# Edge attention: one-hot lane masks moved to the Scalar engine, key loads paired, and gathers unrolled to read the index table directly

A Trainium2 kernel in raw Bass, reviewed for correctness before it was run.

## The reference

~~~python
import numpy as np
import jax
import jax.numpy as jnp
def _softmax(x, axis=-1):
    return jax.nn.softmax(x, axis=axis)
def _gelu(x):
    return jax.nn.gelu(x, approximate=True)
def _silu(x):
    return jax.nn.silu(x)
def _sigmoid(x):
    return jax.nn.sigmoid(x)
def _layernorm(x, axis=-1, eps=1e-05):
    m = jnp.mean(x, axis=axis, keepdims=True)
    v = jnp.var(x, axis=axis, keepdims=True)
    return (x - m) / jnp.sqrt(v + eps)
def _scatter_add(tgt, idx, src, axis=0):
    return tgt.at[idx].add(src)
def _segment_sum(src, seg, n):
    return jax.ops.segment_sum(src, seg, n)
kernel_name = 'mk_gnn_preln_d2_gnn_r16_51bd5f'
def setup_inputs(seed: int=0):
    np.random.seed(seed)
    _w = jnp.asarray
    def _rec_inputs():
        import jax
        import jax.numpy as jnp
        _gk = jax.random.key(seed)
        x = -0.0005121 + 1.001 * jax.random.normal(jax.random.fold_in(_gk, 1), (6250, 128), jnp.float32)
        src = jax.random.randint(jax.random.fold_in(_gk, 2), (100000,), 0, 6250, jnp.int32)
        dst = jnp.minimum((6250 * jax.random.uniform(jax.random.fold_in(_gk, 3), (100000,)) ** 2.0).astype(jnp.int32), 99999)
        _o = jnp.argsort(dst, stable=True)
        src = src[_o]
        dst = dst[_o]
        return (x, src, dst)
    x, src, dst = _rec_inputs()
    def _L0_gnn_setup():
        import jax, jax.numpy as jnp
        import numpy as np
        N = 25000
        E = 25000
        D = 128
        H = 3
        NEG_SLOPE = 0.2
        BN_EPS = 1e-05
        def _gatv2(x, edge_index, Wl, bl, Wr, br, att, bias):
            n = x.shape[0]
            h, d = att.shape
            loops = jnp.arange(n)
            src = jnp.concatenate([edge_index[0], loops])
            dst = jnp.concatenate([edge_index[1], loops])
            xl = (x @ Wl + bl).reshape(n, h, d)
            xr = (x @ Wr + br).reshape(n, h, d)
            e = jax.nn.leaky_relu(xl[src] + xr[dst], NEG_SLOPE)
            score = jnp.einsum('ehd,hd->eh', e, att)
            m = jax.ops.segment_max(score, dst, num_segments=n)
            ex = jnp.exp(score - m[dst])
            denom = jax.ops.segment_sum(ex, dst, num_segments=n)
            alpha = ex / denom[dst]
            out = jax.ops.segment_sum(alpha[:, :, None] * xl[src], dst, num_segments=n)
            return out.reshape(n, h * d) + bias
        def _batchnorm(x, gamma, beta):
            mu = jnp.mean(x, axis=0)
            var = jnp.var(x, axis=0)
            return gamma * (x - mu) * jax.lax.rsqrt(var + BN_EPS) + beta
        key = jax.random.key(seed)
        ks = iter(jax.random.split(key, 32))
        s = 0.1
        p = {}
        p['x'] = jax.random.normal(next(ks), (N, D), jnp.float32)
        p['edge_index'] = jax.random.randint(next(ks), (2, E), 0, N, jnp.int64)
        for i in (1, 2):
            p[f'Wl{i}'] = s * jax.random.normal(next(ks), (D, H * D), jnp.float32)
            p[f'bl{i}'] = jnp.zeros((H * D,), jnp.float32)
            p[f'Wr{i}'] = s * jax.random.normal(next(ks), (D, H * D), jnp.float32)
            p[f'br{i}'] = jnp.zeros((H * D,), jnp.float32)
            p[f'att{i}'] = s * jax.random.normal(next(ks), (H, D), jnp.float32)
            p[f'bc{i}'] = jnp.zeros((H * D,), jnp.float32)
            p[f'g{i}'] = jnp.ones((D,), jnp.float32)
            p[f'be{i}'] = jnp.zeros((D,), jnp.float32)
        p['W1'] = s * jax.random.normal(next(ks), (H * D, D), jnp.float32)
        p['b1'] = jnp.zeros((D,), jnp.float32)
        p['W2'] = s * jax.random.normal(next(ks), (2 * H * D, D), jnp.float32)
        p['b2'] = jnp.zeros((D,), jnp.float32)
        return p
    _L0_gnn_all = _L0_gnn_setup()
    _L0_gnn_in = {k: v for k, v in _L0_gnn_all.items() if k in ('Wl1', 'bl1', 'Wr1', 'br1', 'att1', 'bc1', 'g1', 'be1', 'Wl2', 'bl2', 'Wr2', 'br2', 'att2', 'bc2', 'g2', 'be2', 'W1', 'b1', 'W2', 'b2')}
    del _L0_gnn_all
    def _L1_gnn_setup():
        import jax, jax.numpy as jnp
        import numpy as np
        N_NODES = 3125
        N_EDGES = 50000
        D_MODEL = 128
        N_HEAD = 8
        key = jax.random.key(seed)
        k1, k2, k3, k4, k5 = jax.random.split(key, 5)
        scale = 1.0 / np.sqrt(D_MODEL)
        return {'embeds': jax.random.normal(k1, (N_NODES, D_MODEL), dtype=jnp.float32), 'edge_index': jax.random.randint(k2, (2, N_EDGES), 0, N_NODES, dtype=jnp.int64), 'qTrans': jax.random.normal(k3, (D_MODEL, D_MODEL), dtype=jnp.float32) * scale, 'kTrans': jax.random.normal(k4, (D_MODEL, D_MODEL), dtype=jnp.float32) * scale, 'vTrans': jax.random.normal(k5, (D_MODEL, D_MODEL), dtype=jnp.float32) * scale, 'ln_scale': jnp.ones((D_MODEL,), dtype=jnp.float32), 'ln_bias': jnp.zeros((D_MODEL,), dtype=jnp.float32)}
    _L1_gnn_all = _L1_gnn_setup()
    _L1_gnn_in = {k: v for k, v in _L1_gnn_all.items() if k in ('qTrans', 'kTrans', 'vTrans', 'ln_scale', 'ln_bias')}
    del _L1_gnn_all
    return {'x': x, 'src': src, 'dst': dst, 'L0_gnn_Wl1': _L0_gnn_in['Wl1'], 'L0_gnn_bl1': _L0_gnn_in['bl1'], 'L0_gnn_Wr1': _L0_gnn_in['Wr1'], 'L0_gnn_br1': _L0_gnn_in['br1'], 'L0_gnn_att1': _L0_gnn_in['att1'], 'L0_gnn_bc1': _L0_gnn_in['bc1'], 'L0_gnn_g1': _L0_gnn_in['g1'], 'L0_gnn_be1': _L0_gnn_in['be1'], 'L0_gnn_Wl2': _L0_gnn_in['Wl2'], 'L0_gnn_bl2': _L0_gnn_in['bl2'], 'L0_gnn_Wr2': _L0_gnn_in['Wr2'], 'L0_gnn_br2': _L0_gnn_in['br2'], 'L0_gnn_att2': _L0_gnn_in['att2'], 'L0_gnn_bc2': _L0_gnn_in['bc2'], 'L0_gnn_g2': _L0_gnn_in['g2'], 'L0_gnn_be2': _L0_gnn_in['be2'], 'L0_gnn_W1': _L0_gnn_in['W1'], 'L0_gnn_b1': _L0_gnn_in['b1'], 'L0_gnn_W2': _L0_gnn_in['W2'], 'L0_gnn_b2': _L0_gnn_in['b2'], 'L1_gnn_qTrans': _L1_gnn_in['qTrans'], 'L1_gnn_kTrans': _L1_gnn_in['kTrans'], 'L1_gnn_vTrans': _L1_gnn_in['vTrans'], 'L1_gnn_ln_scale': _L1_gnn_in['ln_scale'], 'L1_gnn_ln_bias': _L1_gnn_in['ln_bias']}
def reference(x, src, dst, L0_gnn_Wl1, L0_gnn_bl1, L0_gnn_Wr1, L0_gnn_br1, L0_gnn_att1, L0_gnn_bc1, L0_gnn_g1, L0_gnn_be1, L0_gnn_Wl2, L0_gnn_bl2, L0_gnn_Wr2, L0_gnn_br2, L0_gnn_att2, L0_gnn_bc2, L0_gnn_g2, L0_gnn_be2, L0_gnn_W1, L0_gnn_b1, L0_gnn_W2, L0_gnn_b2, L1_gnn_qTrans, L1_gnn_kTrans, L1_gnn_vTrans, L1_gnn_ln_scale, L1_gnn_ln_bias):
    import jax
    import jax.numpy as jnp
    def _L0_gnn_ref(x, edge_index, Wl1, bl1, Wr1, br1, att1, bc1, g1, be1, Wl2, bl2, Wr2, br2, att2, bc2, g2, be2, W1, b1, W2, b2):
        import jax, jax.numpy as jnp
        import numpy as np
        N = 25000
        E = 25000
        D = 128
        H = 3
        NEG_SLOPE = 0.2
        BN_EPS = 1e-05
        def _gatv2(x, edge_index, Wl, bl, Wr, br, att, bias):
            n = x.shape[0]
            h, d = att.shape
            loops = jnp.arange(n)
            src = jnp.concatenate([edge_index[0], loops])
            dst = jnp.concatenate([edge_index[1], loops])
            xl = (x @ Wl + bl).reshape(n, h, d)
            xr = (x @ Wr + br).reshape(n, h, d)
            e = jax.nn.leaky_relu(xl[src] + xr[dst], NEG_SLOPE)
            score = jnp.einsum('ehd,hd->eh', e, att)
            m = jax.ops.segment_max(score, dst, num_segments=n)
            ex = jnp.exp(score - m[dst])
            denom = jax.ops.segment_sum(ex, dst, num_segments=n)
            alpha = ex / denom[dst]
            out = jax.ops.segment_sum(alpha[:, :, None] * xl[src], dst, num_segments=n)
            return out.reshape(n, h * d) + bias
        def _batchnorm(x, gamma, beta):
            mu = jnp.mean(x, axis=0)
            var = jnp.var(x, axis=0)
            return gamma * (x - mu) * jax.lax.rsqrt(var + BN_EPS) + beta
        x_in = _gatv2(x, edge_index, Wl1, bl1, Wr1, br1, att1, bc1)
        h = _batchnorm(x_in @ W1 + b1, g1, be1)
        h = jax.nn.relu(h)
        h2 = _gatv2(h, edge_index, Wl2, bl2, Wr2, br2, att2, bc2)
        out = jnp.concatenate([h2, x_in], axis=1) @ W2 + b2
        out = _batchnorm(out, g2, be2)
        return jax.nn.relu(out)
    def _L1_gnn_ref(embeds, edge_index, qTrans, kTrans, vTrans, ln_scale, ln_bias):
        import jax, jax.numpy as jnp
        import numpy as np
        N_NODES = 3125
        N_EDGES = 50000
        D_MODEL = 128
        N_HEAD = 8
        rows = edge_index[0]
        cols = edge_index[1]
        n, d = embeds.shape
        e = rows.shape[0]
        h = N_HEAD
        hd = d // h
        rowEmbeds = embeds[rows]
        colEmbeds = embeds[cols]
        q = (rowEmbeds @ qTrans).reshape(e, h, hd)
        k = (colEmbeds @ kTrans).reshape(e, h, hd)
        v = (colEmbeds @ vTrans).reshape(e, h, hd)
        att = jnp.einsum('ehd,ehd->eh', q, k)
        att = jnp.clip(att, -10.0, 10.0)
        expAtt = jnp.exp(att)
        attNorm = jax.ops.segment_sum(expAtt, rows, num_segments=n)[rows]
        att = expAtt / (attNorm + 1e-08)
        resEdges = (att[:, :, None] * v).reshape(e, d)
        res = jax.ops.segment_sum(resEdges, rows, num_segments=n)
        res = res + embeds
        mu = jnp.mean(res, axis=-1, keepdims=True)
        var = jnp.var(res, axis=-1, keepdims=True)
        out = (res - mu) * jax.lax.rsqrt(var + 1e-06) * ln_scale + ln_bias
        return out
    edge_index = jnp.stack([src, dst])
    h = jnp.maximum(_layernorm(x, axis=-1), 0.0)
    x = x + _L0_gnn_ref(h, edge_index, L0_gnn_Wl1, L0_gnn_bl1, L0_gnn_Wr1, L0_gnn_br1, L0_gnn_att1, L0_gnn_bc1, L0_gnn_g1, L0_gnn_be1, L0_gnn_Wl2, L0_gnn_bl2, L0_gnn_Wr2, L0_gnn_br2, L0_gnn_att2, L0_gnn_bc2, L0_gnn_g2, L0_gnn_be2, L0_gnn_W1, L0_gnn_b1, L0_gnn_W2, L0_gnn_b2)
    h = jnp.maximum(_layernorm(x, axis=-1), 0.0)
    x = x + _L1_gnn_ref(h, edge_index, L1_gnn_qTrans, L1_gnn_kTrans, L1_gnn_vTrans, L1_gnn_ln_scale, L1_gnn_ln_bias)
    return x
_drawn_inputs = setup_inputs
def setup_inputs(seed=0):
    import zlib
    import numpy as np
    out = dict(_drawn_inputs(seed))
    spreads = {'L0_gnn_bl1': (0.0, 0.39),
     'L0_gnn_br1': (0.0, 0.342),
     'L0_gnn_bc1': (0.0, 0.8),
     'L0_gnn_g1': (1.0, 0.2),
     'L0_gnn_be1': (0.0, 0.1),
     'L0_gnn_bl2': (0.0, 0.581),
     'L0_gnn_br2': (0.0, 0.531),
     'L0_gnn_bc2': (0.0, 0.8),
     'L0_gnn_g2': (1.0, 0.2),
     'L0_gnn_be2': (0.0, 0.1),
     'L0_gnn_b1': (0.0, 0.8),
     'L0_gnn_b2': (0.0, 0.8),
     'L1_gnn_ln_scale': (1.0, 0.2),
     'L1_gnn_ln_bias': (0.0, 0.1)}
    factors = {}
    for name, (base, spread) in spreads.items():
        noise = np.random.default_rng([zlib.crc32(name.encode()), seed]).standard_normal(out[name].shape)
        drawn = base * np.exp(spread * noise) if base else spread * noise
        out[name] = jnp.asarray(drawn.astype(out[name].dtype))
    for name, factor in factors.items():
        out[name] = (out[name] * factor).astype(out[name].dtype)
    return out
~~~

## The kernel before

This version passed the check below.

Parts that the change does not touch are left out, as marked.

~~~python
from contextlib import ExitStack
import concourse.bass as bass
from concourse import mybir
F32 = mybir.dt.float32
BF16 = mybir.dt.bfloat16
F16 = mybir.dt.float16
I32 = mybir.dt.int32
ALU = mybir.AluOpType
ACT = mybir.ActivationFunctionType
AX_X = mybir.AxisListType.X
PE, DVE = mybir.EngineType.PE, mybir.EngineType.DVE
ds = bass.ds
P = 128
N, D = 6250, 128
E = 100000
H = 3
HD = H * D
DW = D + 2
HE = H * DW
NB = -(-N // P)
NPAD = NB * P
TAIL = N - (NB - 1) * P
EC = 125
COLS = E // EC
CU = 8
RROWS = COLS // CU
DEEP = 16
MOVE = 8
PAD_KEY = 16384
SLOTROW = 1024
TG = SLOTROW // P
TILES = P * TG
SLOTS = TILES * P
G = 4
GS = 2
GROUPS = -(-((E + N + NB * (GS * P - 1)) // (GS * P)) // 16) * 16
T_DST = GROUPS * GS
CT = 16
CG = CT // GS
CROW = CT + 1
CR = H * CROW
SPARE = NB * HE
MIDDLE = T_DST * P // 2
T_SRC = -(-((E + NB * (P - 1)) // P) // (2 * G)) * 2 * G
assert max(T_DST, T_SRC) <= TILES and GROUPS <= 512
BLOCK_BITS = 6
assert NB <= 1 << BLOCK_BITS and G * BLOCK_BITS <= 24 and TILES % G == 0
LH = 8
KV = 2 * D
VW = D + LH
BIG = 3.0e38
SLOPE = 0.2
NODE_W = max((NB + 1) * HE, 2 * NPAD + NB * VW)
WORK_W = 14200
# ... lines 55 to 99 left out
class Core:
    def __init__(self, nc, ctx):
        self.nc, self.ctx = nc, ctx
        def sb(name, shape, dt):
            return ctx.enter_context(nc.sbuf_tensor(name, shape, dt))
# ... lines 105 to 128 left out
        self.psum = ctx.enter_context(nc.psum_tensor("bank", [P, 8 * 512], F32))
        self.bank = [self.psum[:, i * 512:(i + 1) * 512] for i in range(8)]
        def dram(name, shape, dt):
            return nc.dram_tensor(name, shape, dt, kind="Internal").ap()
# ... lines 133 to 143 left out
    def sem(self, name):
        s = self.nc.alloc_semaphore(name)
        self.passing.append(s)
        return s
    def gather_sem(self, name):
        return self.ctx.enter_context(self.nc.semaphore(name))
    def recycle(self):
# ... lines 151 to 155 left out
        for s in self.passing:
            self.nc.release_semaphore(s)
        self.passing = []
def constants(k, io, by_src):
# ... lines 160 to 165 left out
    with nc.Block() as block:
        @block.gpsimd
        def _(pool):
            nc.gpsimd.iota(row_i, pattern=[[1, P]], base=0, channel_multiplier=0).then_inc(made, 1)
            nc.gpsimd.iota(part_i, pattern=[[1, 1]], base=0, channel_multiplier=1).then_inc(made, 1)
# ... lines 171 to 195 left out
def sort_by_dst(k, io, beside):
    nc = k.nc
    cut = Carver(k.node)
    HALF = CU // 2
# ... lines 200 to 207 left out
    CLASSES = 2 * HALF
# ... lines 209 to 216 left out
    W = HALF * NB
# ... lines 218 to 235 left out
    with nc.Block() as block:
        @block.sync
        def _(sp):
            for name in ("dst", "src"):
                sp.dma_start(raw[name], io[name].rearrange("(r e) -> r e", r=RROWS)).then_inc(loaded, 16)
            sp.wait_ge(lo_ready, 1)
            sp.dma_start(k.lo_edge.rearrange("(r e) -> r e", r=RROWS), lo_b).then_inc(stored, 16)
            sp.wait_ge(stored, 16)
        @block.vector
        def _(dve):
# ... lines 246 to 251 left out
            nc.vector.tensor_copy(lo_b.rearrange("p (c e) -> p c e", e=P)[:, :, 0:EC],
                                  lo_i.rearrange("p (c e) -> p c e", e=EC)).then_inc(lo_ready, 1)
            for n, name in enumerate(("dst", "src")):
                for half in range(2):
# ... lines 256 to 280 left out
    HU = 8
# ... lines 282 to 364 left out
    R = CU
    with nc.Block() as block:
# ... lines 367 to 383 left out
        def _(act):
            def round_table(j, s):
                h = R * j + s
                if later(h, 2):
                    act.wait_ge(looked, h - 1)
                else:
                    act.wait_ge(inited, s + 1)
                nc.scalar.copy(coarse[s % 2], run[s % 2]).then_inc(coarse_set, 1)
            def keep_rows(j, s):
                h = R * j + s
                act.wait_ge(matched, h + 1)
                if later(h, 2):
                    act.wait_ge(looked, h - 1)
                nc.scalar.copy(oh_lo[s % 2].rearrange("p u m -> p (u m)"), flip[s % 2]).then_inc(lo_set, 1)
            def mark_earlier(j, s):
                h = R * j + s
                act.wait_ge(matched, h + 1)
                if later(h, 2):
                    act.wait_ge(looked, h - 1)
                nc.scalar.activation(earlier[s % 2], match[s % 2], ACT.Relu).then_inc(earlier_set, 1)
            pipeline(act, halves, [(1, round_table), (1, keep_rows), (1, mark_earlier)], R)
            beside.on_scalar(act, multiplied, halves)
# ... lines 406 to 410 left out
        def _(pe):
# ... lines 412 to 448 left out
            def count_earlier(j, s):
                h = R * j + s
                pe.wait_ge(earlier_set, h + 1)
                for u in range(HALF):
                    last = nc.tensor.matmul(look[s % 2][:, u * NB:(u + 1) * NB], earlier[s % 2][0:EC, u * P:(u + 1) * P],
                                            hi3[s % 2][:, u, :], start=False, stop=True, skip_group_check=True)
                last.then_inc(looked, 1)
            pipeline(pe, halves, [(1, flip_keys), (1, match_keys), (0, update), (0, look_up), (0, count_earlier)], R)
            beside.on_tensor(pe)
# ... lines 458 to 461 left out
        def _(dve):
            def high_rows(j, s):
                h = R * j + s
                if later(h, 2):
                    dve.wait_ge(looked, h - 1)
                    dve.wait_ge(multiplied, h - 1)
                one_hot_rows(hi3[s % 2], hi, snapped(dve, HALF * h), NB).then_inc(hi_set, 1)
            def key_columns(j, s):
                h = R * j + s
                if later(h, 4):
                    dve.wait_ge(looked, h - 3)
                dve.wait_ge(bc_ready[s // 2], 16 * j + 16)
                part = lo_bc[s // 2][:, s % 2 * HALF * P:(s % 2 + 1) * HALF * P]
                nc.vector.tensor_scalar(oh_loT[s % 4], part, k.part_f[:, 0:1], None, ALU.is_equal).then_inc(ohT_ready, 1)
            def split_table(j, s):
                h = R * j + s
                dve.wait_ge(coarse_set, h + 1)
                if later(h, 2):
                    dve.wait_ge(looked, h - 1)
                nc.vector.tensor_tensor(fine[s % 2], run[s % 2], coarse[s % 2], ALU.subtract).then_inc(fine_set, 1)
            def read_table(j, s):
                h = R * j + s
                dve.wait_ge(looked, h + 1)
                if later(h, 2):
                    dve.wait_ge(ranked, h - 1)
# ... lines 487 to 499 left out
        @block.gpsimd
        def _(pool):
            for b in range(NB):
                n = P if b < NB - 1 else TAIL
                pool.indirect_dma_start(k.rec_d, bass.IndirectOffsetOnAxis(ap=self_pos[0:n, b:b + 1], axis=0),
                                        self_rec[0:n, b, :], None).then_inc(scattered, 16)
            records.write(pool, ranked)
            pool.wait_ge(scattered, 16 * NB)
class Records:
    def __init__(self, k, pay):
        self.k, self.pay = k, pay
        self.pos = k.gather_col[0:EC, 0:COLS]
        self.written = [k.gather_sem(f"r_written{s}") for s in range(DEEP)]
    def write(self, pool, ranked):
        k = self.k
        for c in range(COLS):
            n, turn = c % DEEP, c // DEEP
            if c % 4 == 0:
                pool.wait_ge(ranked, c // 4 + 1)
                pool.nop(nofuse=True)
            if turn:
                pool.wait_ge(self.written[n], 16 * turn)
                pool.nop(nofuse=True)
            pool.indirect_dma_start(k.rec_d, bass.IndirectOffsetOnAxis(ap=self.pos[:, c:c + 1], axis=0),
                                    self.pay[:, c, :], None).then_inc(self.written[n], 16)
        for n in range(DEEP):
            pool.wait_ge(self.written[n], 16 * (COLS // DEEP))
def block_tiles(k, do, total, tot_i, tiles_f, tend, tbase, blk_f, blk_i, junk, whole=1):
    nc = k.nc
# ... lines 529 to 539 left out
class SortBySrc:
# ... lines 541 to 570 left out
    def one_hot(self, act, n, b, out, **sums):
        nc, k, away = self.k.nc, self.k, self.away[n % 2]
        nc.scalar.activation(away, self.hi, ACT.Abs, scale=-1.0, bias=k.iota_f[0:EC, b:b + 1]).then_inc(self.away_ready, 1)
        act.wait_ge(self.away_ready, n + 1)
        return nc.scalar.activation(out, away, ACT.Relu, scale=-1.0, bias=k.ones[0:EC, 0:1], **sums)
# ... lines 576 to 627 left out
    def permute(self):
# ... lines 629 to 710 left out
        def on_scalar(act):
            def scale(j, s, c):
                act.wait_ge(lane_set, c + 1)
                if later(c, MOVE) and s % 2 == 0:
# ... lines 715 to 728 left out
        return on_vector, on_scalar, on_tensor, on_sync
def slot_tables(k, rec, block_dram, gathered, key, tag):
    nc = k.nc
    cut = Carver(k.wide)
# ... lines 733 to 748 left out
    with nc.Block() as block:
        @block.sync
        def _(sp):
# ... lines 752 to 755 left out
            sp.dma_start(edge_i[0:P - 1, 2:4], rec_rows[1:P, 0, :]).then_inc(loaded, 16)
            sp.wait_ge(lo_ready, 1)
            sp.dma_start(k.lo_slot.rearrange("(p s) -> p s", p=P), lo_b).then_inc(stored, 16)
            sp.wait_ge(gates_set, 1)
# ... lines 760 to 766 left out
        def _(dve):
# ... lines 768 to 772 left out
            nc.vector.tensor_copy(lo_f, lo_i).then_inc(rows_ready, 1)
            nc.vector.tensor_copy(lo_b, lo_i).then_inc(lo_ready, 1)
            do(nc.vector.tensor_copy(block_f, block_i))
            do(nc.vector.tensor_copy(of_group, block_f.rearrange("o (g u) -> o g u", u=GS)[:, 0:GROUPS, 0]))
# ... lines 777 to 780 left out
            nc.vector.tensor_tensor(stay[:, 1:GROUPS], of_group[:, 1:GROUPS], of_group[:, 0:GROUPS - 1],
                                    ALU.is_equal).then_inc(stay_set, 1)
            do(nc.vector.tensor_scalar(k.from_col[:, :], of_group, float(HE), None, ALU.mult))
            do(nc.vector.tensor_scalar(at, of_group, float(-NB), float(HE), ALU.add, ALU.mult))
# ... lines 785 to 820 left out
        def _(pe):
# ... lines 822 to 828 left out
            pe.wait_ge(stay_set, 1)
            nc.tensor.matmul(k.bank[4][:, 0:GROUPS], k.ones[0:1, :], stay, start=True, stop=True).then_inc(spread, 1)
def block_words(k, engine, word, n):
    return k.nc.values_load_multi_w_load_instructions(
# ... lines 833 to 861 left out
def norm_parts(k, work, x, rows, scratch, load, tag):
# ... lines 863 to 875 left out
    def on_scalar(act):
# ... lines 877 to 881 left out
        def relu(j, s):
            if reused(j):
                act.wait_ge(turned[s], j)
            nc.scalar.activation(stage[s], rows[:, ds((2 * j + s) * P, P)], ACT.Relu).then_inc(staged[s], 1)
        pipeline(act, NB, [(0, relu)])
    def on_tensor(pe):
# ... lines 888 to 911 left out
def table_parts(k, gathered_w, local_ws, gather_w, local_w, table, local, bias_rows, att, tag, relu=None):
# ... lines 913 to 924 left out
    def on_sync(sp):
# ... lines 926 to 936 left out
        if att is not None:
            sp.dma_start(att_bc, att.rearrange("h d -> (h d)").partition_broadcast(P)).then_inc(loaded, 16)
        def store(j, s):
            sp.wait_ge(copied[s], j + 1)
# ... lines 941 to 955 left out
    def on_scalar(act):
        def take(j, s):
# ... lines 958 to 962 left out
            else:
                nc.scalar.activation(stage[s], rows, ACT.Relu, bias=relu[1], scale=relu[0]).then_inc(staged[s], 1)
        def copy(j, s):
            act.wait_ge(done[s], j + 1)
# ... lines 967 to 970 left out
    def on_vector(dve):
# ... lines 972 to 983 left out
        def keep(j, s):
            dve.wait_ge(done[s], j + 1)
            to = local[:, ds((2 * j + s) * local_w, local_w)]
            if bias_rows:
                nc.vector.tensor_tensor(to, k.bank[2 + s][:, 0:local_w], bias[0], ALU.add).then_inc(kept[s], 1)
            else:
                nc.vector.tensor_copy(to, k.bank[2 + s][:, 0:local_w]).then_inc(kept[s], 1)
# ... lines 991 to 999 left out
def gat_edges(k, att, tag):
    nc = k.nc
    groups, U = GROUPS, 2 * CG
    V = 4
    W = GS * HE
# ... lines 1005 to 1041 left out
    with nc.Block() as block:
        @block.gpsimd
        def _(pool):
            def gather(j, s):
                g = U * j + s
                pool.wait_ge(index_set[s // CG], 16 * j + 16)
                if reused(j):
                    pool.wait_ge(summed, g - U + 1)
                pool.nop(nofuse=True)
                for u in range(GS):
                    at = s * W + u * HE
                    n = s % CG * GS + u
                    pool.indirect_dma_start(ring[:, at:at + HE], None, k.xl,
                                            bass.IndirectOffsetOnAxis(ap=index[s // CG][:, n:n + 1], axis=0)
                                            ).then_inc(gathered[s], 16)
            pipeline(pool, groups, [(0, gather)], U)
        @block.sync
        def _(sp):
# ... lines 1060 to 1062 left out
            def load_index(j, s):
                if s % CG:
                    return
                if reused(j):
                    for n in range(s, s + CG):
                        sp.wait_ge(gathered[n], 16 * GS * j)
                        sp.nop(nofuse=True)
                sp.dma_start(index[s // CG], k.gather_col[:, ds(chunk(j, s) * CT, CT)]).then_inc(index_set[s // CG], 16)
            def load_keys(j, s):
                if s % 2:
                    return
                g = U * j + s
                if later(g, 4):
                    sp.wait_ge(picked, CG * j + s // 2 - 1)
                    sp.nop(nofuse=True)
                sp.dma_start(lo_bc[s // 2 % 2], k.lo_slot[ds(g * (GS * P), 2 * GS * P)].partition_broadcast(P)
                             ).then_inc(lo_ready[s // 2 % 2], 16)
            def load_gates(j, s):
                if s % CG:
# ... lines 1082 to 1095 left out
        def _(pe):
            def look(j, s):
                g = U * j + s
                if s % 2 == 0:
                    pe.wait_ge(picked, CG * j + s // 2 + 1)
                if later(g, 2):
                    pe.wait_ge(added, g - 1)
# ... lines 1103 to 1105 left out
                for u in range(GS):
                    c = (s % 2 * GS + u) * P
                    last = nc.tensor.matmul(pair[s % 2][:, u, 0:HE], pick[s // 2 % 2][:, c:c + P],
                                            k.node[:, ds(columns[0], HE)], start=True, stop=True)
                last.then_inc(looked, 1)
            def sums(j, s):
                g = U * j + s
# ... lines 1113 to 1145 left out
            def turn_back(j, s):
# ... lines 1147 to 1150 left out
                if later(c):
                    pe.wait_ge(weights, c)
                pe.nop(nofuse=True)
                nc.tensor.transpose(cols_in, ex, k.ident[0:CR, 0:CR])
                nc.tensor.matmul(fade_in, k.ones[0:1, :], fade, start=True, stop=True).then_inc(back, 1)
            pipeline(pe, groups, [(-2, turn), (2, look), (-2, turn_ends), (-12, sums), (-2, turn_carry), (-3, turn_back)], U)
        @block.scalar
        def _(act):
# ... lines 1159 to 1168 left out
            def weight(j, s):
                act.wait_ge(weights, chunk(j, s) + 1)
                for u in range(GS):
                    for h in range(H - 1 if s % 2 == 0 else H):
# ... lines 1173 to 1175 left out
            def reduce(j, s):
                g = U * j + s
                c = chunk(j, s)
                act.wait_ge(weighed, g + 1)
                if s % CG == 0:
                    if later(c, 2):
# ... lines 1182 to 1192 left out
        def _(dve):
# ... lines 1194 to 1207 left out
            do(nc.vector.memset(by_head(att_w)[:, :, D + 1:D + 2], -SLOPE))
            def picks(j, s):
                if s % 2:
                    return
                g = U * j + s
                dve.wait_ge(lo_ready[s // 2 % 2], 16 * (4 * j + s // 4) + 16)
                if later(g, 4):
                    dve.wait_ge(looked, g - 2)
                nc.vector.tensor_scalar(pick[s // 2 % 2], lo_bc[s // 2 % 2], k.part_f[:, 0:1], None, ALU.is_equal
                                        ).then_inc(picked, 1)
            def first_lane(j, s):
                if s % CG:
                    return
                dve.wait_ge(picked, CG * j + s // 2 + 1)
                nc.vector.tensor_copy(first[s // CG], pick[s // 2 % 2][:, 0:1]).then_inc(lane_set, 1)
            def add(j, s):
                g = U * j + s
                dve.wait_ge(gathered[s], 16 * GS * j + 16 * GS)
                dve.wait_ge(looked, g + 1)
                if later(g, V):
                    dve.wait_ge(reduced, g - V + 1)
                nc.vector.tensor_tensor(z[s % V].rearrange("p (u e) -> p u e", u=GS), pair[s % 2][:, :, 0:HE],
                                        ring[:, s * W:(s + 1) * W].rearrange("p (u e) -> p u e", u=GS), ALU.add
                                        ).then_inc(added, 1)
            def weigh(j, s):
                g = U * j + s
                dve.wait_ge(added, g + 1)
                zu = z[s % V].rearrange("p (u e) -> p u e", u=GS)
                nc.vector.scalar_tensor_tensor(out=zu, in0=zu, scalar=0.0, in1=att_w.unsqueeze(1).to_broadcast([P, GS, HE]),
                                               op0=ALU.max, op1=ALU.mult).then_inc(weighed, 1)
            def places(j, s):
                g = U * j + s
                if later(g, 2):
                    dve.wait_ge(summed, g - 1)
                key_rows(k, place[s % 2], k.lo_col, g * GS, GS).then_inc(placed, 1)
            def weight(j, s):
                if s % 2:
                    return
                dve.wait_ge(weights, chunk(j, s) + 1)
                rows = ring4[:, s * GS:(s + 1) * GS, H - 1, :]
                nc.vector.tensor_tensor(rows[:, :, 0:D], rows[:, :, 0:D], rows[:, :, D:D + 1].to_broadcast([P, GS, D]),
# ... lines 1249 to 1329 left out
            def spread_weights(j, s):
# ... lines 1331 to 1334 left out
                rows = ring4[:, n * CT:(n + 1) * CT, :, D]
                nc.vector.tensor_copy(rows, cols_in.rearrange("p (h t) -> p t h", t=CROW)[:, 0:CT, :]).then_inc(weights, 1)
                dve.wait_ge(lane_set, c + 1)
                nc.vector.tensor_scalar(fade_col[n], fade_in, -1.0, first[n], ALU.add, ALU.mult).then_inc(dimmed, 1)
# ... lines 1339 to 1348 left out
def node_layer(k, row_biases, mats, outs, tag):
    nc = k.nc
    cut = Carver(k.work)
    M = len(mats)
# ... lines 1353 to 1363 left out
    with nc.Block() as block:
        @block.sync
        def _(sp):
            for b, v in zip(bias, row_biases):
                sp.dma_start(b, v.partition_broadcast(P)).then_inc(loaded, 16)
            for m, v in enumerate(mats):
                sp.dma_start(w[:, m * HD:(m + 1) * HD].rearrange("p (h n) -> p h n", h=H),
# ... lines 1371 to 1431 left out
def batch_norm(k, y, gamma, beta, scale, shift, tag, early=None):
    nc = k.nc
    cut = Carver(k.work[:, 0:400])
    CH = 250
# ... lines 1436 to 1438 left out
    with nc.Block() as block:
# ... lines 1440 to 1447 left out
        def _(act):
            act.wait_ge(var_set, 1)
            nc.scalar.activation(scale, scale, ACT.Sqrt).then_inc(rooted, 1)
        @block.vector
        def _(dve):
# ... lines 1453 to 1459 left out
            do(nc.vector.bn_aggr(agg, stats))
            nc.vector.tensor_scalar(scale, agg[:, 1:2], 1e-5, None, ALU.add).then_inc(var_set, 1)
            dve.wait_ge(rooted, 1)
            do(nc.vector.reciprocal(scale, scale))
# ... lines 1464 to 1472 left out
def gat_layer(k, io, n, relu=None):
# ... lines 1474 to 1478 left out
    gat_edges(k, layer_weights(io, n)["att"], n)
def residual_tables(k, io, scale, shift, x_loaded, h, q_area):
    nc = k.nc
    cut = Carver(k.work)
# ... lines 1483 to 1494 left out
    with nc.Block() as block:
        @block.sync
        def _(sp):
            for c, v in ((0, io["L1_gnn_kTrans"]), (D, io["L1_gnn_vTrans"]), (KV, io["L1_gnn_qTrans"])):
                sp.dma_start(w[:, c:c + D], v).then_inc(weights, 16)
            sp.dma_start(last_bias, io["L1_gnn_ln_bias"].partition_broadcast(P)).then_inc(bias_ready, 16)
            for b in range(NB):
                sp.wait_ge(copied, b + 1)
# ... lines 1503 to 1506 left out
        def _(act):
            for b in range(NB):
                if b >= 4:
                    act.wait_ge(turned, b - 3)
                nc.scalar.activation(stage[b % 4], k.y2[:, at(b)], ACT.Relu, bias=shift, scale=scale).then_inc(staged, 1)
            act.wait_ge(var_set, 1)
            nc.scalar.activation(rstd, rstd, ACT.Sqrt).then_inc(rooted, 1)
            act.wait_ge(shifted, 1)
            for t in range(NB + 3):
                if t < NB:
                    nc.scalar.activation(h[:, at(t)], k.y2[:, at(t)], ACT.Relu, bias=offset[:, t:t + 1],
                                         scale=rstd[:, t:t + 1]).then_inc(normed, 1)
                b = t - 3
                if b >= 0:
# ... lines 1521 to 1525 left out
        def _(pe):
            for b in range(NB):
# ... lines 1528 to 1530 left out
                nc.tensor.transpose(k.bank[b % 4][:, 0:P], stage[b % 4], k.ident[:, :]).then_inc(turned, 1)
            pe.wait_ge(weights, 48)
            for t in range(NB + 2):
                if t < NB:
# ... lines 1535 to 1545 left out
                    nc.tensor.matmul(k.bank[5 + b % 3][:, 0:D], k.hT[:, at(b)], w[:, KV:KV + D], start=True,
                                     stop=True).then_inc(done, 1)
        @block.vector
        def _(dve):
            do = Order(dve, order)
            dve.wait_ge(x_loaded, 32)
            for t in range(NB + 2):
                if t < NB:
                    dve.wait_ge(turned, t + 1)
                    nc.vector.tensor_tensor(k.y2[:, at(t)], k.bank[t % 4][:, 0:P], k.hT[:, at(t)], ALU.add).then_inc(kept, 1)
                if 0 <= t - 1 < NB:
                    dve.wait_ge(kept, t)
                    nc.vector.bn_stats(stats[:, 6 * (t - 1):6 * t], k.y2[:, at(t - 1)]).then_inc(measured, 1)
                if 0 <= t - 2:
                    dve.wait_ge(measured, t - 1)
                    nc.vector.bn_aggr(agg[:, 2 * (t - 2):2 * (t - 1)], stats[:, 6 * (t - 2):6 * (t - 1)]).then_inc(merged, 1)
            dve.wait_ge(merged, NB)
            nc.vector.tensor_scalar(rstd, agg3[:, :, 1], 1e-5, None, ALU.add).then_inc(var_set, 1)
            dve.wait_ge(rooted, 1)
            do(nc.vector.reciprocal(rstd, rstd))
            nc.vector.scalar_tensor_tensor(out=offset, in0=agg3[:, :, 0], scalar=-1.0, in1=rstd, op0=ALU.mult,
                                           op1=ALU.mult).then_inc(shifted, 1)
            dve.wait_ge(bias_ready, 16)
            for t in range(NB + 1):
                if t < NB:
                    dve.wait_ge(flipped, t + 1)
                    nc.vector.tensor_copy(k.hT[:, at(t)], k.bank[t % 2][:, 0:P]).then_inc(moved, 1)
                    nc.vector.tensor_tensor(k.y2[:, at(t)], k.y2[:, at(t)], last_bias, ALU.add).then_inc(added, 1)
                b = t - 1
                if b >= 0:
                    dve.wait_ge(done, b + 1)
                    nc.vector.tensor_copy(q_area[:, at(b)], k.bank[5 + b % 3][:, 0:D]).then_inc(q_kept, 1)
def tile_columns(k, engine, table, tile, n, width):
    return k.nc.values_load_multi_w_load_instructions(
        table[0:1, ds(tile, n)], engines=(engine,), min_val=0, max_val=(NB - 1) * width,
        skip_runtime_bounds_check_because="every block was limited to NB - 1 before it was multiplied")[1]
def edge_attention(k, q_area, acc):
    nc = k.nc
    groups = T_SRC // G
    U, B = 8, 8
    cut = Carver(k.wide)
    kv = [cut(G * KV) for _ in range(B)]
    prod = [cut(G * D) for _ in range(2)]
    pick = [cut(G * P) for _ in range(4)]
    place = [cut(G * P) for _ in range(2)]
    lo_bc = [cut(G * P // 2, BF16) for _ in range(U)]
    att = [cut(G * LH) for _ in range(2)]
    wv = [cut(G * VW) for _ in range(2)]
    w4 = [v.rearrange("p (u w) -> p u w", u=G) for v in wv]
    total = [[k.bank[4 + 2 * n + u // 3][:, u % 3 * VW:(u % 3 + 1) * VW] for u in range(G)] for n in range(2)]
    index = [cut(G, I32) for _ in range(U)]
    of_tile = cut(T_SRC, I32, 1)
    block_f, q_col, acc_col = cut(T_SRC, F32, 1), cut(T_SRC, I32, 1), cut(T_SRC, I32, 1)
    gathered = [k.gather_sem(f"f_gathered{s}") for s in range(U)]
    index_set, lo_ready = ([k.sem(f"f_{n}{s}") for s in range(U)] for n in ("index", "lo"))
    loaded, order, columns_set = k.sem("f_loaded"), k.sem("f_order"), k.sem("f_columns")
    names = ("cleared", "picked", "looked", "mult", "att", "clip", "exp", "weighed", "summed", "added")
    cleared, picked, looked, multiplied, att_set, clipped, exped, weighed, summed, added = (k.sem(f"f_{n}") for n in names)
    with nc.Block() as block:
        @block.gpsimd
        def _(pool):
            def gather(j, s):
                g = U * j + s
                pool.wait_ge(index_set[s], 16 * j + 16)
                if later(g, U):
                    pool.wait_ge(weighed, g - U + 1)
                pool.nop(nofuse=True)
                for u in range(G):
                    pool.indirect_dma_start(kv[s][:, u * KV:(u + 1) * KV], None, k.kv,
                                            bass.IndirectOffsetOnAxis(ap=index[s][:, u:u + 1], axis=0)).then_inc(gathered[s], 16)
            pipeline(pool, groups, [(0, gather)], U)
        @block.sync
        def _(sp):
            sp.dma_start(of_tile, k.block_s[0:T_SRC].rearrange("(o t) -> o t", o=1)).then_inc(loaded, 16)
            def load(j, s):
                g = U * j + s
                if reused(j):
                    sp.wait_ge(gathered[s], 16 * G * j)
                    sp.nop(nofuse=True)
                    sp.wait_ge(picked, g - U + 1)
                    sp.nop(nofuse=True)
                sp.dma_start(lo_bc[s], k.lo_slot_src[ds(g * (G * P), G * P)].partition_broadcast(P)).then_inc(lo_ready[s], 16)
                sp.dma_start(index[s], k.gather_src[:, ds(g * G, G)]).then_inc(index_set[s], 16)
            pipeline(sp, groups, [(0, load)], U)
        @block.tensor
        def _(pe):
            pe.wait_ge(columns_set, 1)
            def look(j, s):
                g = U * j + s
                columns = tile_columns(k, PE, q_col, g * G, G, D)
                pe.wait_ge(picked, g + 1)
                if later(g, 4):
                    pe.wait_ge(multiplied, g - 3)
                for u, at in enumerate(columns):
                    last = nc.tensor.matmul(k.bank[s % 4][:, u * P:(u + 1) * P], pick[s % 4][:, u * P:(u + 1) * P],
                                            q_area[:, ds(at, D)], start=True, stop=True)
                last.then_inc(looked, 1)
            def sums(j, s):
                g = U * j + s
                pe.wait_ge(weighed, g + 1)
                if later(g, 2):
                    pe.wait_ge(added, G * (g - 1))
                for u in range(G):
                    last = nc.tensor.matmul(total[s % 2][u], place[s % 2][:, u * P:(u + 1) * P],
                                            wv[s % 2][:, u * VW:(u + 1) * VW], start=True, stop=True)
                last.then_inc(summed, 1)
            pipeline(pe, groups, [(5, look), (1, sums)], U)
        @block.scalar
        def _(act):
            def weights(j, s):
                g = U * j + s
                act.wait_ge(clipped, g + 1)
                if later(g, 2):
                    act.wait_ge(summed, g - 1)
                nc.scalar.activation(w4[s % 2][:, :, D:VW], att[s % 2].rearrange("p (u h) -> p u h", u=G),
                                     ACT.Exp).then_inc(exped, 1)
            pipeline(act, groups, [(0, weights)], U)
        @block.vector
        def _(dve):
            do = Order(dve, order)
            dve.wait_ge(loaded, 16)
            do(nc.vector.tensor_copy(block_f, of_tile))
            do(nc.vector.tensor_scalar(q_col, block_f, float(D), None, ALU.mult))
            nc.vector.tensor_scalar(acc_col, block_f, float(VW), None, ALU.mult).then_inc(columns_set, 1)
            dve.wait_ge(columns_set, 1)
            nc.vector.memset(acc, 0.0).then_inc(cleared, 1)
            dve.wait_ge(cleared, 1)
            def picks(j, s, g):
                dve.wait_ge(lo_ready[s], 16 * j + 16)
                if later(g, 4):
                    dve.wait_ge(looked, g - 3)
                nc.vector.tensor_scalar(pick[s % 4], lo_bc[s], k.part_f[:, 0:1], None, ALU.is_equal).then_inc(picked, 1)
            def multiply(j, s, g):
                dve.wait_ge(gathered[s], 16 * G * j + 16 * G)
                dve.wait_ge(looked, g + 1)
                keys = kv[s].rearrange("p (u d) -> p u d", u=G)[:, :, 0:D]
                if later(g, 2):
                    dve.wait_ge(att_set, g - 1)
                nc.vector.tensor_tensor(prod[s % 2].rearrange("p (u d) -> p u d", u=G), keys,
                                        k.bank[s % 4][:, 0:G * D].rearrange("p (u d) -> p u d", u=G),
                                        ALU.mult).then_inc(multiplied, 1)
            def reduce(j, s, g):
                dve.wait_ge(multiplied, g + 1)
                if later(g, 2):
                    dve.wait_ge(exped, g - 1)
                nc.vector.tensor_reduce(att[s % 2], prod[s % 2].rearrange("p (q d) -> p q d", d=D // LH), AX_X,
                                        ALU.add).then_inc(att_set, 1)
            def clip(j, s, g):
                dve.wait_ge(att_set, g + 1)
                nc.vector.tensor_scalar(att[s % 2], att[s % 2], -10.0, 10.0, ALU.max, ALU.min).then_inc(clipped, 1)
            def places(j, s, g):
                if later(g, 2):
                    dve.wait_ge(summed, g - 1)
                key_rows(k, place[s % 2], k.lo_src, snapped(dve, g * G), G)
            def weigh(j, s, g):
                dve.wait_ge(exped, g + 1)
                ex = w4[s % 2][:, :, D:VW].unsqueeze(3).to_broadcast([P, G, LH, D // LH])
                v4 = kv[s].rearrange("p (u d) -> p u d", u=G)[:, :, D:KV].rearrange("p u (h d) -> p u h d", h=LH)
                nc.vector.tensor_tensor(w4[s % 2][:, :, 0:D].rearrange("p u (h d) -> p u h d", h=LH), v4, ex,
                                        ALU.mult).then_inc(weighed, 1)
            columns = []
            def find_columns(j, s, g):
                if s % 4 == 0:
                    columns[:] = tile_columns(k, DVE, acc_col, g * G, 4 * G, VW)
                dve.wait_ge(summed, g + 1)
            def add(u):
                def fn(j, s, g):
                    if u > 0 or later(g):
                        dve.wait_ge(added, g * G + u)
                    to = acc[:, ds(columns[s % 4 * G + u], VW)]
                    nc.vector.tensor_tensor(to, to, total[s % 2][u], ALU.add).then_inc(added, 1)
                return fn
            pipeline(dve, groups, [(3, multiply), (0, find_columns), (0, add(0)), (3, reduce), (0, add(1)),
                                   (2, places), (0, add(2)), (3, clip), (7, picks), (0, add(3)), (2, weigh)], U, True)
def finish(k, io, acc, h, x, scratch):
    nc = k.nc
    cut = Carver(k.work)
    CB = 7
    chunks = NB // CB
    assert NB % CB == 0
    rstd, shift, recip = cut(NB), cut(NB), cut(NB * LH)
    stats, agg = cut(NB * 6), cut(NB * 2)
    gain = cut(D)
    names = ("loaded", "order", "measured", "var", "rooted", "shifted", "scaled", "ready", "stored")
    (loaded, order, measured, var_ready, rooted, shifted, scaled, ready,
     stored) = (k.sem(f"z_{n}") for n in names)
    acc3 = acc.rearrange("p (b w) -> p b w", w=VW)
    rows = scratch
    rows3 = rows.rearrange("p (b d) -> p b d", d=D)
    x3 = x.rearrange("p (b d) -> p b d", d=D)
    agg3 = agg.rearrange("p (b f) -> p b f", f=2)
    with nc.Block() as block:
        @block.sync
        def _(sp):
            sp.dma_start(gain, io["L1_gnn_ln_scale"].partition_broadcast(P)).then_inc(loaded, 16)
            for c in range(chunks):
                b0, b1 = c * CB, min((c + 1) * CB, NB - 1)
                sp.wait_ge(ready, c + 1)
                sp.dma_start(io["out"][b0 * P:b1 * P, :].rearrange("(b p) d -> p b d", p=P),
                             rows3[:, b0:b1, :]).then_inc(stored, 16)
            sp.dma_start(io["out"][(NB - 1) * P:N, :], rows[0:TAIL, (NB - 1) * D:NB * D]).then_inc(stored, 16)
            sp.wait_ge(stored, 16 * (chunks + 1))
        @block.scalar
        def _(act):
            act.wait_ge(var_ready, 1)
            nc.scalar.activation(rstd, rstd, ACT.Sqrt).then_inc(rooted, 1)
            act.wait_ge(shifted, 1)
            for b in range(NB):
                last = nc.scalar.activation(rows[:, b * D:(b + 1) * D], rows[:, b * D:(b + 1) * D], ACT.Identity,
                                            bias=shift[:, b:b + 1], scale=rstd[:, b:b + 1])
                if b % CB == CB - 1:
                    last.then_inc(scaled, 1)
        @block.vector
        def _(dve):
            do = Order(dve, order)
            r3 = recip.rearrange("p (b h) -> p b h", h=LH)
            do(nc.vector.tensor_scalar(r3, acc3[:, :, D:VW], 1e-8, None, ALU.add))
            do(nc.vector.reciprocal(recip, recip))
            do(nc.vector.tensor_tensor(rows3.rearrange("p b (h d) -> p b h d", h=LH),
# ... lines 1765 to 1784 left out
def program(nc, io):
    with ExitStack() as ctx:
        k = Core(nc, ctx)
        g = {n: io[f"L0_gnn_{n}"] for n in ("bl1", "bc1", "g1", "be1", "bl2", "bc2", "g2", "be2", "W1", "b1", "W2", "b2")}
        scale = ctx.enter_context(nc.sbuf_tensor("bn_scale", [P, 1], F32))
        shift = ctx.enter_context(nc.sbuf_tensor("bn_shift", [P, 1], F32))
# ... lines 1791 to 1807 left out
_INS = ["x", "src", "dst"] + [f"L0_gnn_{n}" for n in (
    "Wl1", "bl1", "Wr1", "br1", "att1", "bc1", "g1", "be1", "Wl2", "bl2", "Wr2", "br2", "att2", "bc2", "g2", "be2",
    "W1", "b1", "W2", "b2")] + [f"L1_gnn_{n}" for n in ("qTrans", "kTrans", "vTrans", "ln_scale", "ln_bias")]
def kernel(**inputs):
# ... lines 1812 to 1816 left out
    for name in _INS:
        a = np.ascontiguousarray(inputs[name])
        arrays[f"in_{name}"] = a
        io[name] = nc.dram_tensor(f"in_{name}", a.shape, mybir.dt.from_np(a.dtype), kind="ExternalInput").ap()
    io["out"] = nc.dram_tensor("out_0", (N, D), F32, kind="ExternalOutput").ap()
# ... lines 1822 to 1825 left out
~~~

## The change

The change takes work off the Vector engine in `edge_attention` by building the one-hot `pick` masks on ScalarE as `Relu(1 - |p - key|)`. It halves the number of key broadcasts by loading two groups per DMA. It also drops the per-group SBUF-to-SBUF index copies: the Pool queue is unrolled, so each indirect gather takes its offsets from a static column of `k.gather_src`.

~~~diff
--- before.py
+++ after.py
@@ -1587,46 +1587,45 @@
     kv = [cut(G * KV) for _ in range(B)]
     prod = [cut(G * D) for _ in range(2)]
     pick = [cut(G * P) for _ in range(4)]
     place = [cut(G * P) for _ in range(2)]
-    lo_bc = [cut(G * P // 2, BF16) for _ in range(U)]
+    lo_bc = [cut(G * P, BF16) for _ in range(U // 2)]
     att = [cut(G * LH) for _ in range(2)]
     wv = [cut(G * VW) for _ in range(2)]
     w4 = [v.rearrange("p (u w) -> p u w", u=G) for v in wv]
     total = [[k.bank[4 + 2 * n + u // 3][:, u % 3 * VW:(u % 3 + 1) * VW] for u in range(G)] for n in range(2)]
-    index = [cut(G, I32) for _ in range(U)]
     of_tile = cut(T_SRC, I32, 1)
     block_f, q_col, acc_col = cut(T_SRC, F32, 1), cut(T_SRC, I32, 1), cut(T_SRC, I32, 1)
     gathered = [k.gather_sem(f"f_gathered{s}") for s in range(U)]
-    index_set, lo_ready = ([k.sem(f"f_{n}{s}") for s in range(U)] for n in ("index", "lo"))
+    lo_ready = [k.sem(f"f_lo{s}") for s in range(U // 2)]
     loaded, order, columns_set = k.sem("f_loaded"), k.sem("f_order"), k.sem("f_columns")
+    away, away_set = cut(G * P), k.sem("f_away")
     names = ("cleared", "picked", "looked", "mult", "att", "clip", "exp", "weighed", "summed", "added")
     cleared, picked, looked, multiplied, att_set, clipped, exped, weighed, summed, added = (k.sem(f"f_{n}") for n in names)
     with nc.Block() as block:
         @block.gpsimd
         def _(pool):
-            def gather(j, s):
-                g = U * j + s
-                pool.wait_ge(index_set[s], 16 * j + 16)
-                if later(g, U):
-                    pool.wait_ge(weighed, g - U + 1)
-                pool.nop(nofuse=True)
+            for g in range(groups):
+                s = g % B
+                if g >= B:
+                    pool.wait_ge(weighed, g - B + 1)
+                    pool.nop(nofuse=True)
                 for u in range(G):
+                    rows = k.gather_src[:, g * G + u:g * G + u + 1]
                     pool.indirect_dma_start(kv[s][:, u * KV:(u + 1) * KV], None, k.kv,
-                                            bass.IndirectOffsetOnAxis(ap=index[s][:, u:u + 1], axis=0)).then_inc(gathered[s], 16)
-            pipeline(pool, groups, [(0, gather)], U)
+                                            bass.IndirectOffsetOnAxis(ap=rows, axis=0)).then_inc(gathered[s], 16)
         @block.sync
         def _(sp):
             sp.dma_start(of_tile, k.block_s[0:T_SRC].rearrange("(o t) -> o t", o=1)).then_inc(loaded, 16)
             def load(j, s):
+                if s % 2:
+                    return
                 g = U * j + s
                 if reused(j):
-                    sp.wait_ge(gathered[s], 16 * G * j)
+                    sp.wait_ge(picked, g - U + 2)
                     sp.nop(nofuse=True)
-                    sp.wait_ge(picked, g - U + 1)
-                    sp.nop(nofuse=True)
-                sp.dma_start(lo_bc[s], k.lo_slot_src[ds(g * (G * P), G * P)].partition_broadcast(P)).then_inc(lo_ready[s], 16)
-                sp.dma_start(index[s], k.gather_src[:, ds(g * G, G)]).then_inc(index_set[s], 16)
+                sp.dma_start(lo_bc[s // 2], k.lo_slot_src[ds(g * (G * P), 2 * G * P)].partition_broadcast(P)
+                             ).then_inc(lo_ready[s // 2], 16)
             pipeline(sp, groups, [(0, load)], U)
         @block.tensor
         def _(pe):
             pe.wait_ge(columns_set, 1)
@@ -1658,9 +1657,18 @@
                 if later(g, 2):
                     act.wait_ge(summed, g - 1)
                 nc.scalar.activation(w4[s % 2][:, :, D:VW], att[s % 2].rearrange("p (u h) -> p u h", u=G),
                                      ACT.Exp).then_inc(exped, 1)
-            pipeline(act, groups, [(0, weights)], U)
+            def picks(j, s):
+                g = U * j + s
+                act.wait_ge(lo_ready[s // 2], 16 * j + 16)
+                lanes = lo_bc[s // 2][:, s % 2 * G * P:(s % 2 + 1) * G * P]
+                nc.scalar.activation(away, lanes, ACT.Abs, scale=-1.0, bias=k.part_f[:, 0:1]).then_inc(away_set, 1)
+                act.wait_ge(away_set, g + 1)
+                if later(g, 4):
+                    act.wait_ge(looked, g - 3)
+                nc.scalar.activation(pick[s % 4], away, ACT.Relu, scale=-1.0, bias=k.ones[:, 0:1]).then_inc(picked, 1)
+            pipeline(act, groups, [(0, weights), (4, picks)], U)
         @block.vector
         def _(dve):
             do = Order(dve, order)
             dve.wait_ge(loaded, 16)
@@ -1669,13 +1677,8 @@
             nc.vector.tensor_scalar(acc_col, block_f, float(VW), None, ALU.mult).then_inc(columns_set, 1)
             dve.wait_ge(columns_set, 1)
             nc.vector.memset(acc, 0.0).then_inc(cleared, 1)
             dve.wait_ge(cleared, 1)
-            def picks(j, s, g):
-                dve.wait_ge(lo_ready[s], 16 * j + 16)
-                if later(g, 4):
-                    dve.wait_ge(looked, g - 3)
-                nc.vector.tensor_scalar(pick[s % 4], lo_bc[s], k.part_f[:, 0:1], None, ALU.is_equal).then_inc(picked, 1)
             def multiply(j, s, g):
                 dve.wait_ge(gathered[s], 16 * G * j + 16 * G)
                 dve.wait_ge(looked, g + 1)
                 keys = kv[s].rearrange("p (u d) -> p u d", u=G)[:, :, 0:D]
@@ -1715,9 +1718,9 @@
                     to = acc[:, ds(columns[s % 4 * G + u], VW)]
                     nc.vector.tensor_tensor(to, to, total[s % 2][u], ALU.add).then_inc(added, 1)
                 return fn
             pipeline(dve, groups, [(3, multiply), (0, find_columns), (0, add(0)), (3, reduce), (0, add(1)),
-                                   (2, places), (0, add(2)), (3, clip), (7, picks), (0, add(3)), (2, weigh)], U, True)
+                                   (2, places), (0, add(2)), (3, clip), (0, add(3)), (2, weigh)], U, True)
 def finish(k, io, acc, h, x, scratch):
     nc = k.nc
     cut = Carver(k.work)
     CB = 7
~~~

## The check

The check is the build for the chip, then a run in the instruction-level simulator with its race detector on. The run must end, and the outputs must be finite and agree with the reference within bounds. The ways it can end:

A. it passes
B. a data race: two accesses to the same memory (SBUF, PSUM or DRAM) that nothing orders, a PSUM bank conflict among them
C. a semaphore race: a wait that different increments can meet, or an increment or clear that is not ordered with a wait and can change what the wait sees
D. deadlock or hang: instructions wait on each other for ever, whether the build finds the cycle, the simulator stops, or the run times out
E. NaN or inf turns up in an output or on the way
F. wrong values: finite, but they differ from the reference by more than the check allows
G. a read of memory that was never written or still holds another tile's data, or an access out of bounds
H. the build refuses the kernel: no space, an operand or instruction that the hardware rules do not allow, or a check of the builder such as low-precision accumulation
I. the chip stops the program with an error

## The review, before the run

Sizes: `T_SRC` = 832, so `groups` = 208, which is 26 trips of U = 8.

**`away`, the new scratch.** It is a single buffer. The Abs writes it, `act.wait_ge(away_set, g + 1)` orders the Relu's read after that write, and the next group's Abs overwrites it. No semaphore shows Relu(g) finished before Abs(g+1) starts.
- In the prologue the two are adjacent apart from a `lo_ready` wait.
- In steady state `weights(g-3)` lies between them. Its waits (`clipped` g-2, `summed` g-4) reach back only to `look(g-1)`, so they prove Relu(g-1) and not Relu(g).
- What remains is the engine's own order. ScalarE is strict FIFO and both instructions stream the same range forwards, so a later write should not overtake an earlier read. The Trainium skill's VectorE page documents only the same-engine read-after-write as unsafe, and that one is waited for here.
- Against this, `SortBySrc.one_hot` keeps two buffers (`self.away[n % 2]`), and `multiply` waits on `att_set` before it rewrites `prod`. A detector that demands a semaphore for same-engine write-after-read would report this place. It deserves the least trust.

**`pick[s % 4]`.** ACT writes it and PE reads it after `picked` reaches g+1. Reuse waits for `looked` ≥ g-3, which is look(g-4). Safe.

**`lo_bc`.**
- There are four buffers of 512 words, or 1024 bf16, which matches the `2 * G * P` DMA.
- The reload for even g waits for `picked` ≥ g-6, so picks g-8 and g-7 are both done. Each Relu follows its Abs through `away_set`, so the reads of `lo_bc` are covered.
- `lo_ready[s // 2]` rises by 16 per trip and both picks wait for 16j+16. Only one DMA per semaphore is ever in flight.
- The last read ends at 206·512 + 1024 = 106496 = 832·128, the same range as before.

**Gathers.**
- `kv[g % 8]` is rewritten after `weighed` ≥ g-7, which is weigh(g-8). That in turn follows multiply(g-8).
- Each slot gets 4·16 increments per trip, and `multiply` waits for 64j+64.
- Column g·G+u equals the old `index[s][:, u]`.
- A static offset column in SBUF is the form `Records.write` already uses with `gather_col`. `gather_src` is taken to be in SBUF too; its allocation is not shown.
- The first eight groups now start with no wait. Their inputs come from earlier Blocks, and other phases already rely on the boundary between Blocks; `finish` reads `acc` with no wait.

**Deadlock.**
- ACT runs weights(t), picks(t+4). PE runs look(t+5), sums(t+1). DVE runs multiply(t+3) through weigh(t+2).
- picks(g) needs weights(g-4) and look(g-4). weights(g-4) needs clip(g-4) and sums(g-6). On PE, sums(g-6) follows look(g-2), which needs picks(g-2).
- The chain from picks(g) comes back to picks(g-2), a smaller group. Placing DVE iteration t at time t, weights(g) fits at about g-2.2, picks(g) at g-6.15, look(g) at g-6.0 and sums(g) at g-1.05. All constraints hold.
- Start-up: picks 0 to 3 run before weights(0), which needs only look(0) and clip(0). picks(4) then needs look(0). No cycle.

**Numerics.** Lane keys are exact in bf16. The result is 1 at equality and 0 elsewhere. The same pair of activations already works in `one_hot`. `part_f` and `ones` cover 128 partitions.

**PSUM.** Banks 0–3 and 4–7 keep their old guards (`multiplied`, `added`). ACT does not touch PSUM here.

**Space.** `lo_bc` is unchanged at 2048 words, `away` adds 512 and `index` frees 32. The carve grows from about 18848 to 19328 words of `k.wide`, whose size is not shown. An overflow would stop the build. `k.work` plus an `hT` area would be 20472 words, so it probably fits.

**Semaphores.** Sixteen (`index_set`, `lo_ready`) become five. Each compute counter is raised by one engine, in order.

Chances: A 57%, B 26%, C 2%, D 3%, E 1%, F 2%, G 2%, H 6%, I 1%.

Forecast: A

## The result

The version failed with a data race.

~~~text
RaceCondition: Single-core race (core 0)
WRITE(feat_area) without proper synchronization with prior op READ(feat_area) which is Activation instruction #13333, but this WRITE is only synchronized with Activation instructions through #13332.
Prior Instruction I-24814 : ACT Activation wait:S[f_away]>=1 out=[dt.float32@feat_area_set+15488:[[26744, 128], [1, 512]]] in=[dt.float32@feat_area_set+25088:[[26744, 128], [1, 512]], dt.float32@ones_set:[[128, 128], [1, 1]], -1, 0] func=ActivationFunctionType.Relu  update:S[f_picked]++1
Current Instruction I-24816 : ACT Activation wait:S[f_lo0]>=16 out=[dt.float32@feat_area_set+25088:[[26744, 128], [1, 512]]] in=[dt.bfloat16@feat_area_set+37632:[[53488, 128], [1, 512]], dt.float32@part_f_set:[[1, 128], [1, 1]], -1, 0] func=ActivationFunctionType.Abs  update:S[f_away]++1
~~~

## The repair

A later version passed the same check. Against the failing version:

~~~diff
--- before.py
+++ after.py
@@ -1592,19 +1592,19 @@
     att = [cut(G * LH) for _ in range(2)]
     wv = [cut(G * VW) for _ in range(2)]
     w4 = [v.rearrange("p (u w) -> p u w", u=G) for v in wv]
     total = [[k.bank[4 + 2 * n + u // 3][:, u % 3 * VW:(u % 3 + 1) * VW] for u in range(G)] for n in range(2)]
     of_tile = cut(T_SRC, I32, 1)
     block_f, q_col, acc_col = cut(T_SRC, F32, 1), cut(T_SRC, I32, 1), cut(T_SRC, I32, 1)
     gathered = [k.gather_sem(f"f_gathered{s}") for s in range(U)]
     lo_ready = [k.sem(f"f_lo{s}") for s in range(U // 2)]
     loaded, order, columns_set = k.sem("f_loaded"), k.sem("f_order"), k.sem("f_columns")
-    away, away_set = cut(G * P), k.sem("f_away")
+    away, away_set = [cut(G * P) for _ in range(2)], k.sem("f_away")
     names = ("cleared", "picked", "looked", "mult", "att", "clip", "exp", "weighed", "summed", "added")
     cleared, picked, looked, multiplied, att_set, clipped, exped, weighed, summed, added = (k.sem(f"f_{n}") for n in names)
     with nc.Block() as block:
         @block.gpsimd
         def _(pool):
             for g in range(groups):
                 s = g % B
                 if g >= B:
                     pool.wait_ge(weighed, g - B + 1)
@@ -1656,23 +1656,25 @@
                 act.wait_ge(clipped, g + 1)
                 if later(g, 2):
                     act.wait_ge(summed, g - 1)
                 nc.scalar.activation(w4[s % 2][:, :, D:VW], att[s % 2].rearrange("p (u h) -> p u h", u=G),
                                      ACT.Exp).then_inc(exped, 1)
             def picks(j, s):
                 g = U * j + s
                 act.wait_ge(lo_ready[s // 2], 16 * j + 16)
                 lanes = lo_bc[s // 2][:, s % 2 * G * P:(s % 2 + 1) * G * P]
-                nc.scalar.activation(away, lanes, ACT.Abs, scale=-1.0, bias=k.part_f[:, 0:1]).then_inc(away_set, 1)
+                if later(g, 2):
+                    act.wait_ge(picked, g - 1)
+                nc.scalar.activation(away[s % 2], lanes, ACT.Abs, scale=-1.0, bias=k.part_f[:, 0:1]).then_inc(away_set, 1)
                 act.wait_ge(away_set, g + 1)
                 if later(g, 4):
                     act.wait_ge(looked, g - 3)
-                nc.scalar.activation(pick[s % 4], away, ACT.Relu, scale=-1.0, bias=k.ones[:, 0:1]).then_inc(picked, 1)
+                nc.scalar.activation(pick[s % 4], away[s % 2], ACT.Relu, scale=-1.0, bias=k.ones[:, 0:1]).then_inc(picked, 1)
             pipeline(act, groups, [(0, weights), (4, picks)], U)
         @block.vector
         def _(dve):
             do = Order(dve, order)
             dve.wait_ge(loaded, 16)
             do(nc.vector.tensor_copy(block_f, of_tile))
             do(nc.vector.tensor_scalar(q_col, block_f, float(D), None, ALU.mult))
             nc.vector.tensor_scalar(acc_col, block_f, float(VW), None, ALU.mult).then_inc(columns_set, 1)
             dve.wait_ge(columns_set, 1)
~~~

## Which parts matter

Each of these was run through the same check:

- only the part of the repair at lines 1665 to 1665 (from `nc.scalar.activation(away, lanes, ACT.Abs, scale=-1.0, bias=k.part_f[:`) of the failing version: was refused by the build ("AssertionError: activation partition size mismatch: AP[0] has 512 partitions, AP[1] has 128 partitions /   line 1672, in _: pipeline(act, groups, [(0, weights), (4, picks)], U) /   line 86, in pipeline: at(t // unroll, t % unroll)")
- only the part of the repair at lines 1669 to 1669 (from `nc.scalar.activation(pick[s % 4], away, ACT.Relu, scale=-1.0, bias=k.o`) of the failing version: was refused by the build ("AssertionError: activation partition size mismatch: AP[0] has 128 partitions, AP[1] has 512 partitions /   line 1670, in _: pipeline(act, groups, [(0, weights), (4, picks)], U) /   line 86, in pipeline: at(t // unroll, t % unroll)")
- the repair without its part at lines 1601 to 1601 (from `away, away_set = cut(G * P), k.sem("f_away")`) of the failing version: was refused by the build ("AssertionError: activation partition size mismatch: AP[0] has 512 partitions, AP[1] has 128 partitions /   line 1672, in _: pipeline(act, groups, [(0, weights), (4, picks)], U) /   line 86, in pipeline: at(t // unroll, t % unroll)")

## Why

**The fault.** `away` is one buffer, `away, away_set = cut(G * P), k.sem("f_away")`. Every `picks` call writes it with the Abs and reads it with the Relu. The write-then-read pair is ordered by `act.wait_ge(away_set, g + 1)`. The other direction, Relu(g) reading before Abs(g+1) writes, has no semaphore.

**Tying the message to trips.** The prior instruction waits for `S[f_away]>=1`. That is `g + 1` with g = 0, so it is Relu(0).

The current instruction waits for `S[f_lo0]>=16`, so j = 0 and s is 0 or 1. Offsets in the message count elements. `pick[0]` lies at 15488. Four `pick` buffers (2048) and two `place` buffers (1024) follow, so `lo_bc[0]` starts at 18560 float32 words, which is 37120 bf16 elements. The Abs reads at 37632 = 37120 + 512, the second half, so s = 1 and this is Abs(1). Both instructions name offset 25088, which is `away`.

**What was known when Abs(1) issued.** In the prologue ACT runs picks 0 to 3 before `weights(0)`. The order is Abs(0), wait `away_set` 1, Relu(0), wait `lo_ready[0]` 16, Abs(1). The `away_set` wait proves Abs(0) finished. The `lo_ready` wait proves only that a DMA landed. Relu(0) is Activation #13333, and the Activation just before it is Abs(0). That fits "only synchronized with Activation instructions through #13332".

**Later trips.** By the code the gap persists. `weights(g-3)` stands between Relu(g) and Abs(g+1). Its `summed` wait reaches sums(g-5), which on PE follows look(g-1), which waited for Relu(g-1). Relu(g) stays uncovered. The run shows only the first pair.

**The repair.** It makes `away` a list of two, indexes both activations with `away[s % 2]`, and adds `act.wait_ge(picked, g - 1)` under `later(g, 2)`. Relu(g-2) is the increment that brings `picked` to g-1, so Abs(g) writes `away[g % 2]` only after its last reader has completed. This is a real order, so it cures the race and does not merely hide it. The wait looks back to an earlier instruction of the same queue, so it cannot close a cycle.

The paired key loads, the unrolled gathers and the smaller set of semaphores are untouched by the repair and have nothing to do with this message.

**What is not settled.** All three partial runs were refused by the build, because in each `away` is still a single tile while one or both activations index it as a list. They show that the indexed activations need the list, not which edit removes the race.

Two buffers without the new wait might be enough. In code order Abs(g) would then follow the wait that proves Abs(g-1) complete. The message's "through" suggests the detector then also counts Relu(g-2), which comes earlier in the same queue. Not run.

One buffer with `act.wait_ge(picked, g)` before the Abs should also be enough, with less overlap. Not run. The repair's own threshold of g - 1 would be too low for one buffer, since it proves only Relu(g-2).

## On a chip

Nothing shown settles whether this would do harm on a chip. The Trainium skill's page "PSUM — Partial Sum Buffer" says the ScalarE queue is strict FIFO. By the code the Relu starts first over the same 512 elements in the same direction, so damage looks unlikely; but "ScalarE: Activation LUTs" says back-to-back ACTIVATEs overlap, and neither page measures a same-engine write after a read.

## The review in hindsight

The review found the exact place, counted that the waits "prove Relu(g-1) and not Relu(g)", and called it the part that "deserves the least trust", yet forecast A with B at 26%.

The step that went wrong is "a later write should not overtake an earlier read". That argues about what the engine would probably do. The check asks whether a wait orders the two accesses, and none does. The support offered was that the skill's page documents only read-after-write as unsafe, which does not say that write-after-read counts as ordered.

The review itself cited the counter-evidence. On the Vector engine, `multiply` waits `dve.wait_ge(att_set, g - 1)` before rewriting `prod`, although `reduce` on that engine is its only reader. `one_hot`, the same Abs and Relu pair in code that had passed, alternates `self.away[n % 2]`. The first orders same-engine reuse with a wait and the second spaces it out with a second buffer; the new code dropped both habits.

The remaining closures, on `pick`, `lo_bc`, the gathers, deadlock and space, agree with the repaired version passing; it adds one wait and 512 words and leaves those parts as they were.

## What to carry to other kernels

When an operation is split in two through a scratch buffer on one engine, check both directions: the wait from writer to reader, and the wait from the last reader to the next writer. In this check, program order on one engine did not order an Activation's write after the previous Activation's read. Choose the number of buffers and the wait threshold together: with n buffers used in rotation, the write for group g needs proof that the reader of group g-n has completed.
